# A change to a kernel

A Trainium2 kernel in raw Bass. Each change is traced through the code before it is run; then its result is given, and at the end why.

## The inputs

The reference program's inputs, by name, type and shape:

~~~text
L0_attn_hidden_states: float32 [16, 256, 128]
L0_attn_Wq: float32 [128, 128]
L0_attn_bq: float32 [128]
L0_attn_Wk: float32 [128, 128]
L0_attn_bk: float32 [128]
L0_attn_Wv: float32 [128, 128]
L0_attn_bv: float32 [128]
L0_attn_W1: float32 [128, 128]
L0_attn_b1: float32 [128]
L0_attn_W2: float32 [128, 16]
L0_attn_b2: float32 [16]
L0_ffn_router_w: float32 [32, 128]
L0_ffn_router_bias: float32 [32]
L0_ffn_gate_w: float32 [32, 128, 128]
L0_ffn_up_w: float32 [32, 128, 128]
L0_ffn_down_w: float32 [32, 128, 128]
L0_ffn_sgate_w: float32 [512, 128]
L0_ffn_sup_w: float32 [512, 128]
L0_ffn_sdown_w: float32 [128, 512]
L1_attn_ln1_g: float32 [128]
L1_attn_ln1_b: float32 [128]
L1_attn_ln2_g: float32 [128]
L1_attn_ln2_b: float32 [128]
L1_attn_time_decay: float32 [128]
L1_attn_time_first: float32 [128]
L1_attn_time_mix_k: float32 [128]
L1_attn_time_mix_v: float32 [128]
L1_attn_time_mix_r: float32 [128]
L1_attn_att_Wk: float32 [128, 128]
L1_attn_att_Wv: float32 [128, 128]
L1_attn_att_Wr: float32 [128, 128]
L1_attn_att_Wo: float32 [128, 128]
L1_attn_cm_k: float32 [128]
L1_attn_cm_r: float32 [128]
L1_attn_ffn_Wk: float32 [512, 128]
L1_attn_ffn_Wr: float32 [128, 128]
L1_attn_ffn_Wv: float32 [128, 512]
L1_ffn_shared_w1: float32 [512, 128]
L1_ffn_shared_w2: float32 [128, 512]
L1_ffn_experts_w1: float32 [8, 512, 128]
L1_ffn_experts_w2: float32 [8, 128, 512]
L1_ffn_gate_w: float32 [8, 128]
~~~

## The kernel

This version passes the check below. Parts that the changes do not touch are left out, as marked.

~~~python
import itertools
from contextlib import ExitStack
import numpy as np
import concourse.bass as bass
from concourse import mybir
F32 = mybir.dt.float32
F32R = mybir.dt.float32r
BF16 = mybir.dt.bfloat16
I32 = mybir.dt.int32
ALU = mybir.AluOpType
ACT = mybir.ActivationFunctionType
AX = mybir.AxisListType
P = 128
NB, T = 16, 256
TILES = NB * T // P
GROUPS = 8
TPG = TILES // GROUPS
# ... lines 18 to 20 left out
N = TILES * P
# ... lines 22 to 75 left out
def build(nc, a, out):
    top = ExitStack()
    with top:
# ... lines 79 to 90 left out
        def plain_semaphore(name):
# ... lines 92 to 105 left out
        h_tok = keep("h_tok", N)
# ... lines 107 to 196 left out
        with ExitStack() as s:
            x_loaded = [semaphore("x_loaded") for _ in range(XPARTS)]
            made = semaphore("constants_made")
            with nc.Block() as block:
                @block.sync
                def _(sp):
                    per = NB // XPARTS
                    for i in range(XPARTS):
                        sp.dma_start(x_tok[:, i * per * T:(i + 1) * per * T].rearrange("p (b u c) -> p b u c", u=TPB, c=P),
# ... lines 206 to 226 left out
def attention0(nc, a, env):
    x_tok, y_tok, h_tok = env["x_tok"], env["y_tok"], env["h_tok"]
    ident, ones = env["ident"], env["ones"]
    phase = ExitStack()
    with phase:
# ... lines 232 to 243 left out
        with ExitStack() as s:
            def tb(name, cols, dt=F32, rows=P):
                return s.enter_context(nc.sbuf_tensor(name, [rows, cols], dt))
            sem = lambda n: env["semaphore"](n)
# ... lines 248 to 256 left out
            rows_fm = {"q": h_tok, "k": y_tok}
# ... lines 258 to 277 left out
            with nc.Block() as block:
                @block.sync
                def _(sp):
                    for n in w:
                        sp.dma_start(w[n][:, :], a[n]).then_inc(weights, 16)
                    for n in b:
                        sp.dma_start(b[n][:, :], a[n]).then_inc(weights, 16)
                    for i, n in enumerate("qk"):
                        sp.dma_start(w_qk[:, i * P:(i + 1) * P], a["W" + n]).then_inc(weights, 16)
                        sp.dma_start(b_qk[:, i * P:(i + 1) * P],
                                     a["b" + n].rearrange("c o -> o c").partition_broadcast(P)).then_inc(weights, 16)
                    sp.wait_ge(cleared, FROM + 4)
                    for r in range(2):
                        sp.dma_start(w2[:, r * HR:r * HR + HEADS], a["W2"]).then_inc(weights, 16)
                        sp.dma_start(b2[r * HR:r * HR + HEADS, :], a["b2"]).then_inc(weights, 16)
                    for rows, done in zip(env["sorted_rows"], env["rows_cleared"]):
                        for x in rows:
                            sp.dma_start(x.rearrange("(p n) c -> p n c", p=P),
# ... lines 296 to 305 left out
                def _(pe):
                    env["transposes"](pe, h_tok, ps[6:8], rows_ready, fm_ps, fm_sb, range(GPH))
                    pe.wait_ge(weights, FROM + WLOADS * 16)
                    hf = h_fm[:, :].rearrange("p (b t l) -> p l b t", t=HI, l=LO)
                    for half in range(2):
# ... lines 311 to 322 left out
                        if not half:
                            env["transposes"](pe, h_tok, ps[6:8], rows_ready, fm_ps, fm_sb, range(GPH, GROUPS))
# ... lines 325 to 395 left out
                def _(dve):
# ... lines 397 to 414 left out
                    def normed(g):
                        for t in range(g * TPG, (g + 1) * TPG):
                            last = nc.vector.tensor_scalar(h_tok[:, t * P:(t + 1) * P], x_tok[:, t * P:(t + 1) * P],
# ... lines 418 to 490 left out
            sem = lambda n: env["semaphore"](n)
# ... lines 492 to 785 left out
def routed(nc, a, env, layer):
    x_tok, y_tok, h_tok, ident = (env[n] for n in ("x_tok", "y_tok", "h_tok", "ident"))
    stats, mean, rstd, spread = (env[n] for n in ("stats", "mean", "rstd", "spread"))
    gated = layer == 0
    E, K, SH, WE = ((E0, K0, SH0, WE0), (E1, K1, CH1, WE1))[layer]
    pre = f"e{layer}_"
    LW = E + 8
    NP, PT, GPP = 2, TILES // 2, GROUPS // 2
    PE_COLS = PT * E
    JT = -(-(K * PT + E - 1) // TPG) * TPG
    JQ = JT // TPG
    QUADS = NP * JQ
    ROWS = JT * P
    SU = GROUPS * SH
    XB, YB, GB, LAG = 4, 4, 4 if gated else 5, 9 if gated else 6
# ... lines 801 to 805 left out
    assert ROWS == (ROWS0, ROWS1)[layer]
    ys = [nc.dram_tensor(f"{pre}ys{i}", (ROWS, P), F32, kind="Internal").ap() for i in range(1 if gated else NP)]
    if gated:
        assert ROWS == ROWS0
        ys.append(env["ys0"])
    OVER = NP - 1 if gated else NP
    RUNS = ((0, JQ), (JQ, QUADS)) if gated else ((0, QUADS),)
    sem = lambda n: env["semaphore"](pre + n)
    plain = lambda n: env["plain_semaphore"](pre + n)
    with ExitStack() as s:
        def tb(name, cols, dt=F32, rows=P):
            return s.enter_context(nc.sbuf_tensor(pre + name, [rows, cols], dt))
        def bank(name, n=1):
            return s.enter_context(nc.psum_tensor(pre + "ps_" + name, [P, n * GW], F32))
        SPLIT = (("sgate0", SH * P), ("sup0", SH * P)) if gated else (("sw1", SH * P),)
        w_hi = {n: tb(n + "_hi", c, F32R) for n, c in SPLIT}
        w_lo = {n: tb(n + "_lo", c, F32R) for n, c in SPLIT}
        w_down = tb("w_down", SH * P)
        w_all = tb("w_all", E * WE)
        router, bias = tb("router", E), tb("bias", E) if gated else None
        if gated:
            scale_y, shift_y, shift_x = tb("scale_y", TILES), tb("shift_y", TILES), tb("shift_x", TILES)
        else:
            scale_y, shift_y, shift_x = env["scale_y1"], env["shift_y1"], env["shift_x1"]
        ADDED, SCALED, NORMED = (0, 0, 0) if gated else (GPP, 2, 2)
        logits, left = tb("logits", PT * LW), tb("left", PT * LW)
        best, chosen, total = tb("best", PT * 8), tb("chosen", PT * 8), tb("total", PT)
        mask = tb("mask", PE_COLS, BF16)
        later, ones_bf = tb("later", P, BF16), tb("ones_bf", P, BF16)
        flow, one_row = tb("flow", PE_COLS), tb("one_row", E)
        count, padded, ends, base = (tb(n, E) for n in ("count", "padded", "ends", "base"))
        upto = tb("upto", PE_COLS)
        tile_start, below, owner = tb("tile_start", 1), tb("below", E), tb("owner", 1)
        gates, places = tb("gates", TILES * E), tb("places", TILES * E)
        place8 = tb("place8", TILES * 8)
        rows_of = env["rows_of0"] if gated else tb("rows_of", TILES * K, I32)
        tile_cols = tb("tile_cols", NP * JT, I32, rows=1)
        pick, weight = tb("pick", PE_COLS), env["weight0"] if gated else tb("weight", K * TILES)
        HB, TB = 4, 2 if gated else 3
        hidden, h_turned = ([tb(f"{n}{i}", GW) for i in range(k)] for n, k in (("hidden", HB), ("h_turned", TB)))
        x_rows = [tb(f"x_rows{i}", GW) for i in range(XB)]
        w_stage = x_rows[:len(SPLIT)]
        OWN = 4 if gated else GROUPS
        h_hi, h_lo = ([tb(f"{n}{i}", GW, F32R) for i in range(OWN)] for n in ("h_hi", "h_lo"))
        h_fm = [tb(f"h_fm{i}", GW) for i in range(OWN)]
        with ExitStack() as lent:
            def early(name, dt=F32):
                return [lent.enter_context(nc.sbuf_tensor(f"{pre}{name}{g}", [P, GW], dt)) for g in range(OWN, GROUPS)]
            h_hi, h_lo, h_fm = h_hi + early("h_hi", F32R), h_lo + early("h_lo", F32R), h_fm + early("h_fm")
        y_rows = [tb(f"y_rows{i}", GW) for i in range(YB)]
        got = [tb(f"got{i}", K * P) for i in range(GB)]
        if gated:
            x_turned = [tb(f"x_turned{i}", GW) for i in range(2)]
        else:
            x_hi, x_lo = ([tb(f"{n}{i}", GW, F32R) for i in range(2)] for n in ("x_hi", "x_lo"))
            w_low = tb("w_low", E * CH1 * P, F32R)
            low_cols = tb("low_cols", NP * JT, I32, rows=1)
            up_rounded, up_lo, up_made, x_rest = map(sem, ("up_rounded", "up_lo", "up_made", "x_rest"))
        L = logits[:, :].rearrange("p (t e) -> p t e", e=LW)
        R = left[:, :].rearrange("p (t e) -> p t e", e=LW)
        B = best[:, :].rearrange("p (t e) -> p t e", e=8)
        C = chosen[:, :].rearrange("p (t e) -> p t e", e=8)
        M = mask[:, :].rearrange("p (t e) -> p t e", e=E)
        G = gates[:, :].rearrange("p (t e) -> p t e", e=E)
        PL = places[:, :].rearrange("p (t e) -> p t e", e=E)
        P8 = place8[:, :].rearrange("p (t e) -> p t e", e=8)
        if gated:
            ps_gu = [bank(f"gu{i}", 2) for i in range(2)]
            ring = [bank(f"ring{i}") for i in range(4)]
            ps_t, ps_l, ps_count, ps_sum = ring[0], ring[1], ring[2], [ring[3], ring[0]]
        else:
            ps_up, ps_hh, ps_yy = ([bank(f"{n}{i}") for i in range(2)] for n in ("up", "h", "y"))
            ps_x, ps_l = [bank("x")], bank("l")
            ps_t, ps_count, ps_sum = ps_x[0], ps_hh[0], ps_yy
        small, big, staged = map(sem, ("small", "big", "staged"))
        hi_made, lo_made, constants = map(sem, ("hi_made", "lo_made", "constants"))
        y_scaled, y_normed, x_added, x_scaled = map(sem, ("y_scaled", "y_normed", "x_added", "x_scaled"))
        stats_own, root_own, hi_sb, table_read = map(sem, ("stats_own", "root_own", "hi_sb", "table_read"))
        h_ready, fm_ps, fm_sb, lo_sb, logit_ps, logit_sb = map(
            sem, ("h_ready", "fm_ps", "fm_sb", "lo_sb", "logit_ps", "logit_sb"))
        shifted, exped, mask_ready, counted, summed, ranked, placed, owner_ready, owner_ps = map(
            sem, ("shifted", "exped", "mask_ready", "counted", "summed", "ranked", "placed", "owner_ready", "owner_ps"))
        dve_own, gate_ps, up_ps, silu_ready, hidden_ready, sum_ps, sum_out = map(
            sem, ("dve_own", "gate_ps", "up_ps", "silu_ready", "hidden_ready", "sum_ps", "sum_out"))
        scattered = [plain(f"scattered{i}") for i in range(GROUPS)]
        loaded = [sem(f"loaded{i}") for i in range(XB)]
        stored = [sem(f"stored{i}") for i in range(YB)]
        gathered = [plain(f"gathered{i}") for i in range(GB)]
        x_ps, x_sb, first_ps, t_silu, t_hidden, h_ps, h_sb, y_ps, y_sb = map(
            sem, ("x_ps", "x_sb", "first_ps", "t_silu", "t_hidden", "h_ps", "h_sb", "y_ps", "y_sb"))
        combined, own = sem("combined"), sem("own")
        c_loaded = sem("c_loaded") if gated else None
        normed, x_ready = sem("normed"), sem("x_ready")
        x_stats_done = sem("x_stats_done") if gated else sem("out_stored")
        def bank_h(n):
            return ring[3 * (n + TURN_H) % 4] if gated else ps_hh[n % 2]
        def bank_x(n):
            return ring[(3 * (n - TURN_X) + 1) % 4] if gated else ps_x[0]
        def bank_y(n):
            return ring[(3 * (n + DOWN) + 2) % 4] if gated else ps_yy[n % 2]
        def up_part(e):
            return w_all[:, e * WE:e * WE + CH1 * P]
        def tile(x, t):
            return x[:, t * P:(t + 1) * P]
        def group(x, g):
            return x[:, g * GW:(g + 1) * GW]
        with nc.Block() as block:
            @block.sync
            def _(sp):
                sp.dma_start(router[:, :], a["router" if gated else "gate_w1"]).then_inc(small, 16)
                if gated:
                    sp.dma_start(bias[:, :], a["router_bias"].partition_broadcast(P)).then_inc(small, 16)
                for i, (n, c) in enumerate(SPLIT):
                    sp.dma_start(w_stage[i][:, :], a[n]).then_inc(staged, 16)
                sp.dma_start(w_down[:, :], a["sdown0" if gated else "sw2"]).then_inc(big, 16)
                WC = E // 4 * WE
                for i in range(4):
                    sp.dma_start(w_all[:, i * WC:(i + 1) * WC],
                                 a["w0" if gated else "w1"][:, i * WC:(i + 1) * WC]).then_inc(big, 16)
                if gated:
                    for n in RWKV_IN:
                        sp.dma_start(env["c_in"][n][:, :], a[n]).then_inc(c_loaded, 16)
                sp.wait_ge(lo_made, FROM + len(SPLIT))
                def load(n):
                    part, q = divmod(n, JQ)
                    if q == 0:
                        for g in range(part * GPP, (part + 1) * GPP):
                            sp.wait_ge(scattered[g], 16 * TPG * K)
                    if n >= XB:
                        sp.wait_ge(x_ps, FROM + n - XB + 1)
                    sp.dma_start(x_rows[n % XB][:, :].rearrange("p (t c) -> p t c", c=P),
                                 xs[part][q * GW:(q + 1) * GW].rearrange("(t p) c -> p t c", p=P)).then_inc(
                                     loaded[n % XB], 16)
                def store(m):
                    sp.wait_ge(y_sb, FROM + m + 1)
                    sp.dma_start(ys[m // JQ][m % JQ * GW:(m % JQ + 1) * GW].rearrange("(t p) c -> p t c", p=P),
                                 y_rows[m % YB][:, :].rearrange("p (t c) -> p t c", c=P)).then_inc(stored[m % YB], 16)
                for first, end in RUNS:
                    for n in range(first, end + LAG):
                        if n < end:
                            load(n)
                        if n - LAG >= first:
                            store(n - LAG)
                if not gated:
                    for g in range(GROUPS):
                        sp.wait_ge(x_ready, FROM + g + 1)
                        sp.dma_start(env["out"][g * BPG:(g + 1) * BPG].rearrange("b (u p) c -> p b u c", p=P),
                                     group(x_tok, g).rearrange("p (b u c) -> p b u c", u=TPB, c=P)).then_inc(
                                         x_stats_done, 16)
                    sp.wait_ge(x_stats_done, FROM + 16 * GROUPS)
                else:
                    for i in range(YB):
                        sp.wait_ge(stored[i], FROM + 16 * ((QUADS - 1 - i) // YB + 1))
                    sp.wait_ge(c_loaded, FROM + 16 * len(RWKV_IN))
            @block.gpsimd
            def _(pool):
                nc.gpsimd.memset(ones_bf[:, :], 1.0).then_inc(constants, 1)
                nc.gpsimd.memset(later[:, :], -1.0).then_inc(constants, 1)
                nc.gpsimd.memset(one_row[:, :], 1.0).then_inc(constants, 1)
                flow3 = flow[:, :].rearrange("p (e t) -> p e t", t=PT)
                nc.gpsimd.memset(flow3[:, :, 0:1], 0.0).then_inc(constants, 1)
                nc.gpsimd.memset(flow3[:, :, 1:PT], 1.0).then_inc(constants, 1)
                nc.gpsimd.iota(tile_start[:, 0:1], pattern=[[P * P, 1]], base=0, channel_multiplier=P,
                               allow_small_or_imprecise_dtypes=True).then_inc(constants, 1)
                pool.wait_ge(constants, FROM + 6)
                nc.gpsimd.affine_select(out=later[:, :], in_=later[:, :], compare_op=ALU.is_ge, fill=0.0, base=0,
                                        pattern=[[-1, P]], channel_multiplier=1).then_inc(constants, 1)
                for i, (n, c) in enumerate(SPLIT):
                    pool.wait_ge(staged, FROM + 16 * len(SPLIT))
                    nc.gpsimd.tensor_copy(w_hi[n][:, :], w_stage[i][:, :]).then_inc(hi_made, 1)
                    pool.wait_ge(hi_made, FROM + i + 1)
                    nc.gpsimd.tensor_tensor(w_lo[n][:, :], w_stage[i][:, :], w_hi[n][:, :].bitcast(F32),
                                            ALU.subtract).then_inc(lo_made, 1)
# ... lines 979 to 984 stand in the diff
                        for k in range(K):
# ... lines 986 to 993 stand in the diff
                        pool.wait_ge(stored[i], FROM + 16 * ((last - 1 - i) // YB + 1))
                    for t in range(part * PT, (part + 1) * PT):
                        if t >= GB:
                            pool.wait_ge(combined, FROM + t - GB + 1)
                        for k in range(K):
                            nc.gpsimd.indirect_dma_start(
                                out=got[t % GB][:, k * P:(k + 1) * P], out_offset=None, in_=ys[part],
                                in_offset=bass.IndirectOffsetOnAxis(ap=rows_of[:, t * K + k:t * K + k + 1], axis=0),
                                bounds_check=ROWS - 1).then_inc(gathered[t % GB], 16)
            @block.tensor
            def _(pe):
                def turn(g):
                    if g >= NORMED:
                        pe.wait_ge(h_ready, FROM + g + 1 - NORMED)
                    pe.wait_ge(fm_sb, FROM + g)
                    for t in range(TPG):
                        last = nc.tensor.transpose(ps_t[:, t * P:(t + 1) * P], tile(h_tok, g * TPG + t), ident[:, :])
                    last.then_inc(fm_ps, 1)
                def route(g):
                    if g == 0:
                        pe.wait_ge(small, FROM + (32 if gated else 16))
                    pe.wait_ge(fm_sb, FROM + g + 1)
                    i = g % GPP
                    if i == 0 and g:
                        pe.wait_ge(owner_ps, FROM + g // GPP)
                        pe.wait_ge(table_read, FROM + g // GPP)
                    for t in range(TPG):
                        last = nc.tensor.matmul(ps_l[:, (i * TPG + t) * E:(i * TPG + t + 1) * E],
                                                h_fm[g][:, t * P:(t + 1) * P], router[:, :], start=True, stop=True)
                    last.then_inc(logit_ps, 1)
                def totals(part):
                    if part == 0:
                        pe.wait_ge(constants, FROM + 7)
                    pe.wait_ge(mask_ready, FROM + part + 1)
                    nc.tensor.matmul(ps_count[:, 0:PE_COLS], ones_bf[:, :], M.rearrange("p t e -> p e t"),
                                     start=True, stop=True).then_inc(counted, 1)
                def ranks(part):
                    pe.wait_ge(summed, FROM + part + 1)
                    nc.tensor.matmul(ps_count[:, 0:PE_COLS], later[:, :], mask[:, :], start=True, stop=True).then_inc(ranked, 1)
                def owners(part):
                    pe.wait_ge(owner_ready, FROM + part + 1)
                    nc.tensor.matmul(ps_l[0:1, 0:P], owner[:, :], ident[:, :], start=True, stop=True).then_inc(owner_ps, 1)
                def products(dst, name, o, g):
                    wh, wl = w_hi[name][:, o:o + P], w_lo[name][:, o:o + P]
                    nc.tensor.matmul(dst, wl, h_hi[g][:, :], start=True, stop=False)
                    nc.tensor.matmul(dst, wh, h_lo[g][:, :], start=False, stop=False)
                    return nc.tensor.matmul(dst, wh, h_hi[g][:, :], start=False, stop=True)
                def shared_first(n):
                    g, i = divmod(n, SH)
                    if n == 0:
                        pe.wait_ge(lo_made, FROM + len(SPLIT))
                    if i == 0:
                        pe.wait_ge(lo_sb, FROM + g + 1)
                    pe.wait_ge(hidden_ready, FROM + max(n - 1, 0))
                    if gated:
                        products(ps_gu[n % 2][:, 0:GW], "sgate0", i * P, g).then_inc(gate_ps, 1)
                        products(ps_gu[n % 2][:, GW:2 * GW], "sup0", i * P, g).then_inc(up_ps, 1)
                    else:
                        products(ps_up[n % 2][:, :], "sw1", i * P, g).then_inc(up_ps, 1)
                def shared_second(n):
                    g, i = divmod(n, SH)
                    if n == 0:
                        pe.wait_ge(big, FROM + 16 * 5)
                    if i == 0:
                        pe.wait_ge(sum_out, FROM + max(g - len(ps_sum) + 1, 0))
                    pe.wait_ge(hidden_ready, FROM + n + 1)
                    for t in range(TPG):
                        last = nc.tensor.matmul(ps_sum[g % len(ps_sum)][:, t * P:(t + 1) * P],
                                                hidden[n % HB][:, t * P:(t + 1) * P], w_down[:, i * P:(i + 1) * P],
                                                start=(i == 0 and t == 0), stop=(i == SH - 1), skip_group_check=True)
                    last.then_inc(sum_ps, 1)
                def unit(n):
                    shared_first(n)
                    if n >= BEHIND:
                        shared_second(n - BEHIND)
                for g in range(GPP + 1):
                    if g < GPP:
                        turn(g)
                    if g:
                        route(g - 1)
# ... lines 1074 to 1142 left out
                def up_wide(n):
                    q, t = divmod(n, TPG)
# ... lines 1145 to 1165 left out
                def down_wide(n):
                    q, t = divmod(n, TPG)
# ... lines 1168 to 1200 left out
            def combine_slot(n):
                if gated:
                    trio, i = divmod(n - JQ - 2, 3)
                    return 2 * trio + i if trio >= 0 and i < 2 and 2 * trio + i < PT else None
                trio, i = divmod(n - JT - 12, 3)
                return 2 * trio + i if trio >= 0 and i < 2 and 2 * trio + i < PT else None
            @block.scalar
            def _(act):
# ... lines 1209 to 1214 left out
                def norm_x(g):
                    if g // 2 >= SCALED:
                        act.wait_ge(x_scaled, FROM + g // 2 + 1 - SCALED)
                    for t in range(g * TPG, (g + 1) * TPG):
                        last = nc.scalar.activation(tile(h_tok, t), tile(x_tok, t), ACT.Identity,
# ... lines 1220 to 1227 left out
                def exps(part):
                    act.wait_ge(shifted, FROM + part + 1)
                    dst = G[:, part * PT:(part + 1) * PT]
# ... lines 1231 to 1334 left out
            def _(dve):
# ... lines 1336 to 1345 left out
                def x_scales(pair):
                    t0, t1 = 2 * pair * TPG, 2 * (pair + 1) * TPG
# ... lines 1348 to 1372 left out
                def logits_in(part):
                    dve.wait_ge(logit_ps, FROM + (part + 1) * GPP)
                    src = ps_l[:, 0:PE_COLS].rearrange("p (t e) -> p t e", e=E)
                    if gated:
                        ins = nc.vector.tensor_tensor(L[:, :, 0:E], src, bias[:, :].unsqueeze(1).broadcast_to([P, PT, E]),
# ... lines 1378 to 1382 left out
                def choose(part):
                    t0, t1 = part * PT, (part + 1) * PT
# ... lines 1385 to 1387 left out
                    for t in range(PT):
# ... lines 1389 to 1392 left out
                    first = B[:, :, 0:1].broadcast_to([P, PT, E])
                    nc.vector.tensor_tensor(g, L[:, :, 0:E], first, ALU.subtract).then_inc(shifted, 1)
                    c.link(nc.vector.tensor_copy(C[:, :, 0:K], B[:, :, 0:K]))
                    for t in range(PT):
# ... lines 1397 to 1402 left out
                def shares(part):
                    g = G[:, part * PT:(part + 1) * PT]
# ... lines 1405 to 1409 left out
                    c.link(nc.vector.tensor_tensor(g, g, total[:, :].unsqueeze(2).broadcast_to([P, PT, E]), ALU.mult))
                def bases(part):
                    dve.wait_ge(counted, FROM + part + 1)
                    here = ps_count[:, 0:PE_COLS]
                    tot = here.rearrange("p (e t) -> p e t", t=PT)
# ... lines 1415 to 1422 left out
                def place(part):
                    t0, t1 = part * PT, (part + 1) * PT
# ... lines 1425 to 1427 left out
                    c.link(nc.vector.tensor_tensor(PL[:, t0:t1], upto[:, :].rearrange("p (e t) -> p t e", t=PT), rank, ALU.add))
# ... lines 1429 to 1432 left out
                    c.link(nc.vector.tensor_scalar(rows_of[:, t0 * K:t1 * K].rearrange("p (t k) -> p t k", k=K),
                                                   P8[:, t0:t1, 0:K], -1.0, None, ALU.add))
# ... lines 1435 to 1445 left out
                def weigh(part):
                    t0, t1 = part * PT, (part + 1) * PT
                    g = G[:, t0:t1]
                    pick3 = pick[:, :].rearrange("p (t e) -> p t e", e=E)
                    for k in range(K):
                        c.link(nc.vector.tensor_tensor(pick3, PL[:, t0:t1], P8[:, t0:t1, k:k + 1].broadcast_to([P, PT, E]),
# ... lines 1452 to 1540 left out
                def combine(t):
                    dve.wait_ge(gathered[t % GB], 16 * K * (t // GB + 1))
                    y = tile(y_tok, t)
                    for k in range(K):
# ... lines 1545 to 1547 left out
                        if k < K - 1:
# ... lines 1549 to 1618 left out
                late = [t for t in range(OVER * PT) if t not in map(combine_slot, range(steps))]
# ... lines 1620 to 1623 left out
                if gated:
                    dve.wait_ge(x_stats_done, FROM + PT)
def rwkv(nc, a, env):
    x_tok, y_tok, h_tok, ident = env["x_tok"], env["y_tok"], env["h_tok"], env["ident"]
# ... lines 1628 to 1632 left out
    with ExitStack() as s:
        def tb(name, cols, dt=F32, rows=P):
            return s.enter_context(nc.sbuf_tensor("c_" + name, [rows, cols], dt))
        def pair(name, cols):
# ... lines 1637 to 1641 left out
        sem = lambda n: env["semaphore"]("c_" + n)
# ... lines 1643 to 1651 left out
        xa, xc = pair("xa", BPG * W1T), pair("xc", BPG * W1T)
        f_mix = {n: tb("f_mix_" + n, GW) for n in "kr"}
        rest = {n: tb("rest_of_" + n, GW) for n in ("cm_k", "cm_r")}
        kvr = {n: pair(n, GW) for n in names}
        peak, gaps = tb("peak", BPG * W1T), tb("gaps", GW)
        turn_at, turn_back = tb("turn_at", 1), tb("turn_back", 1)
        ex = pair("ex", KINDS * GW)
        wkv = pair("wkv", GW)
# ... lines 1660 to 1666 left out
        GPP, PT, GB = GROUPS // 2, TILES // 2, 2 * TPG
# ... lines 1668 to 1693 left out
        def tile(x, g, t):
            return x[:, (g * TPG + t) * P:(g * TPG + t + 1) * P]
        def col(x, g, t):
            return x[:, g * TPG + t:g * TPG + t + 1]
        with nc.Block() as block:
            @block.sync
            def _(sp):
                for n in ("ffn_Wk", "ffn_Wv"):
                    sp.dma_start(mats[n][:, :], a[n]).then_inc(loaded, 16)
                sp.wait_ge(loaded, FROM + 32)
            @block.vector
            def _(dve):
# ... lines 1706 to 1805 left out
                def attended(g):
                    dve.wait_ge(o_ps, FROM + g + 1)
                    dve.wait_ge(h_rows, FROM + g + 1)
                    nc.vector.tensor_tensor(group(h_tok, g), ps_o[:, :], group(h_tok, g), ALU.add).then_inc(o_sb, 1)
                    dve.wait_ge(o_sb, FROM + g + 1)
                    dve.wait_ge(rows2, FROM + g)
                    env["group_stats"](cn, group(h_tok, g), g_stats)
# ... lines 1813 to 1823 left out
                def rows_out(g):
                    dve.wait_ge(prod_ready, FROM + g + 1)
                    nc.vector.scalar_tensor_tensor(group(y_tok, g), prod[:, :], 0.5, group(h_tok, g), ALU.mult,
# ... lines 1827 to 1834 left out
                def gathered_in(j):
                    g = GPP + j
                    for t in range(g * TPG, (g + 1) * TPG):
                        dve.wait_ge(gathered[t % GB], 16 * K0 * ((t - PT) // GB + 1))
# ... lines 1839 to 1874 left out
                def front_y():
                    dve.wait_ge(stats_done, FROM + PT)
                    yield from front_root(stats[:, 0:PT * 6], mean[:, 0:PT], scale_y1[:, 0:PT], spread[:, 0:PT],
                                          shift_y1[:, 0:PT], front_scaled, slice(0, PT))
                def front_x(half):
                    t0, t1 = half * PT // 2, (half + 1) * PT // 2
# ... lines 1881 to 1893 left out
                def second_stream(n):
                    if 0 <= n - 1 < GPP:
                        yield from tail_added(n - 1)
                    if n in (2, 4):
                        yield from row_scales(PT + (n - 2) * TPG, PT + n * TPG)
# ... lines 1899 to 1923 left out
            def _(act):
                nc.scalar.activation(decay[:, :], vec["time_decay"][:, :], ACT.Exp).then_inc(derived, 1)
                def rows_in(g):
# ... lines 1927 to 1931 left out
                    for t in range(TPG):
                        last = nc.scalar.activation(tile(h_tok, g, t), tile(x_tok, g, t), ACT.Identity,
# ... lines 1934 to 1976 left out
                def rows_mid(g):
                    act.wait_ge(scaled2, FROM + g + 1)
                    for t in range(TPG):
                        last = nc.scalar.activation(tile(y_tok, g, t), tile(h_tok, g, t), ACT.Identity,
# ... lines 1981 to 1993 left out
                def front_norm_x(g):
                    act.wait_ge(front_ready, FROM + g // 2 + 1)
                    for t in range(TPG):
                        last = nc.scalar.activation(tile(h_tok, g, t), tile(x_tok, g, t), ACT.Identity,
# ... lines 1998 to 2035 left out
            def _(pool):
                for t in range(PT, TILES):
                    if t - PT >= GB:
                        pool.wait_ge(combined, FROM + ((t - PT - GB) // TPG + 1) * TPG)
                    for k in range(K0):
                        nc.gpsimd.indirect_dma_start(
                            out=got[t % GB][:, k * P:(k + 1) * P], out_offset=None, in_=env["ys0"],
                            in_offset=bass.IndirectOffsetOnAxis(ap=rows_of0[:, t * K0 + k:t * K0 + k + 1], axis=0),
                            bounds_check=ROWS0 - 1).then_inc(gathered[t % GB], 16)
# ... lines 2045 to 2149 left out
~~~

## The check

Each version is built for the chip and then run in the instruction-level simulator with its race detector on. The run must end, and the outputs must be finite and agree with the reference within bounds. A version can fail by a data race, a semaphore race, a deadlock, NaN or inf, wrong values, a read of memory that it has not written, or a refusal by the build. The simulator fills memory that was never written with NaN and refuses most reads of bytes that still belong to an earlier tile.

## Change 1, to the kernel above

~~~diff
--- before.py
+++ after.py
@@ -979,6 +979,11 @@
                 if gated:
                     env["renew_semaphores"](pool)
                 pool.wait_ge(cleared, 16 * NP)
+                def landed_behind(n):
+                    if n % 2 == 0 or n < 3:
+                        return
+                    g, m = divmod(n - 2, TPG * K)
+                    pool.wait_ge(scattered[g], 16 * (m + 1))
                 for part in range(NP):
                     pool.wait_ge(placed, FROM + part + 1)
                     for t in range(part * PT, (part + 1) * PT):
@@ -986,8 +991,7 @@
                             nc.gpsimd.indirect_dma_start(
                                 out=xs[part], out_offset=bass.IndirectOffsetOnAxis(ap=rows_of[:, t * K + k:t * K + k + 1], axis=0),
                                 in_=tile(h_tok, t), in_offset=None, bounds_check=ROWS - 1).then_inc(scattered[t // TPG], 16)
-                        if (t + 1) * K % 8 == 0:
-                            pool.wait_ge(scattered[t // TPG], 16 * K * (t % TPG + 1))
+                            landed_behind(t * K + k)
                 for part in range(OVER):
                     last = (part + 1) * JQ
                     for i in range(YB):
~~~

### Trace

1. Hunk one adds the helper `landed_behind(n)` on the Pool queue: for odd n ≥ 3 it waits on `scattered[g]` at `16 * (m + 1)`, with `g, m = divmod(n - 2, TPG * K)`. Hunk two removes the wait `scattered[t // TPG], 16 * K * (t % TPG + 1)`, taken when `(t + 1) * K % 8 == 0`, and calls the helper after every scatter with n = `t * K + k`. Touched: eight `scattered` semaphores, `xs[part]`, `h_tok`, `rows_of` through DMA reads. No buffer, bank or shape changes.

2. Indices. TILES = 16·256/128 = 32, GROUPS = 8, TPG = 4. K0 and K1 are in lines left out, so group size is S = 4K. The scatter n increments `scattered[t // TPG]`; t // 4 equals n // 4K, so divmod on n−2 names the semaphore which scatter n−2 increments, and m is its rank in that group. Last n is 32K−1; n−2 lies in group 7 whenever S > 2, so no index exceeds 7. The indexing holds.

3. Can the new wait never be met? For n = 3 (S ≥ 4), scatters 0 to 3 are issued before it and the wait is 32 of 64 possible. At the last n, the wait asks for 16·(S−2), of a possible 16·S in group 7. The helper always asks for no more than has been issued ahead on that same queue, so no deadlock comes from it.

4. Is the data still ordered for the consumers? The reader of `xs[part]` is the sync load: `sp.wait_ge(scattered[g], 16 * TPG * K)` for each group of the part when q == 0. That is the full total of each group, so every row has landed before a load. The removed wait was not the one guarding the loads.

5. Does dropping the old wait free `h_tok` or `rows_of` too early? The scatters read `tile(h_tok, t)` and `rows_of[:, t * K + k]`. In `place(part)` the second part writes columns from `t0 * K`, which are different columns. Later writers of the `h_tok` tiles that a scatter has read stand in the next phase, and before that the loads have waited for all eight group totals. This closes on the `sp.wait_ge(scattered[g], ...)` line.

6. What did the removed wait guarantee as a count? At tile t it asked for 16·K·(t % 4 + 1), exactly the sum of every scatter issued so far into that group. No further increment of that semaphore could be outstanding, so only complete landing of all could meet it.

7. What does the new wait ask against what is in flight? Take n = 3: scatters 0, 1, 2 and 3 are all issued into `scattered[0]` when S ≥ 4, with maximum 64; the wait is 32. Scatter 1 is meant. The Trainium skill's DMA page states that SWDGE posts +1 from all 16 engines, which finish independently, and that two DMAs in flight on one semaphore can fill each other's count. So 32 can be reached with some of scatter 0 or 1 missing and some of 2 or 3 present.

8. Does an earlier wait on the same queue exclude that? At n = 5 the wait is 64 with six scatters issued (if S ≥ 6): scatters 4 and 5 can contribute up to 32. The earlier wait at n = 3 only fixed a count of 32, not which DMAs gave it. A middle trip inside a group is alike: two later scatters always compete. Only where n−2 is the last of its group, m + 1 = S, do the later two go to `scattered[g + 1]`, and the wait is exact.

9. Does same-queue order help? The same page says that descriptors of one queue start in order but that later ones do not prove earlier writes, and nothing orders the 16 engines. So the increments of n−1 and n are not ordered with this wait.

10. Is it harmless since nothing reads behind it? The values come out right by step 4. The check, however, counts as a fault a wait that different increments can meet, and this one is such a wait on the first trip. Elsewhere the printed DMA waits take a full total (`small`, `staged`, `big`), or one semaphore per slot (`loaded[n % XB]`, `gathered[t % GB]`).

11. Weighing. Indices, deadlock and data order close. What remains is the partial-count wait at n = 3, present on every schedule, in layer 0 first. The forecast is a semaphore race on `scattered[0]`; the residual doubt is whether the detector takes Pool-queue DMA increments as ordered.

Verdict before the run: it fails with a semaphore race (chance of passing: 21 in 100).

### Result

The version failed with a semaphore race.

~~~text
SemaphoreRace: Pool (I-2800) waits for semaphore $220 e0_scattered0_118 >= 32, which can be met by Pool (I-2788) (incremented it to 16), Pool (I-2791) (incremented it to 32) and also by Pool (I-2794) (incremented it to 48), Pool (I-2797) (incremented it to 64): on hardware the wait may pass after either.
~~~

## Trying a fix

Step 7 found this fault: `e0_scattered0_118 >= 32` is meant for I-2788 and I-2791, but I-2794 and I-2797 can also meet it. This repair keeps later pairs off that semaphore until its wait; rotating each part's four existing semaphores preserves the lag and load totals.

~~~diff
--- before.py
+++ after.py
@@ -983,6 +983,6 @@
                     if n % 2 == 0 or n < 3:
                         return
-                    g, m = divmod(n - 2, TPG * K)
-                    pool.wait_ge(scattered[g], 16 * (m + 1))
+                    half, m = divmod(n // 2 - 1, PT * K // 2)
+                    pool.wait_ge(scattered[half * GPP + m % GPP], 32 * (m // GPP + 1))
                 for part in range(NP):
                     pool.wait_ge(placed, FROM + part + 1)
@@ -991,5 +991,6 @@
                             nc.gpsimd.indirect_dma_start(
                                 out=xs[part], out_offset=bass.IndirectOffsetOnAxis(ap=rows_of[:, t * K + k:t * K + k + 1], axis=0),
-                                in_=tile(h_tok, t), in_offset=None, bounds_check=ROWS - 1).then_inc(scattered[t // TPG], 16)
+                                in_=tile(h_tok, t), in_offset=None, bounds_check=ROWS - 1).then_inc(
+                                    scattered[part * GPP + (t * K + k) // 2 % GPP], 16)
                             landed_behind(t * K + k)
                 for part in range(OVER):
~~~

Each wait now asks for every increment issued into its semaphore; the next pair there is issued only afterwards. A part has 8K pairs over four semaphores, hence 64K increments each, exactly the `16 * TPG * K` which `load` awaits. No semaphore is added. The risk is a left-out reader that takes `scattered[g]` as group g alone, or one that leaned on the removed full drain. No printed line does either, so a pass is likely. Chance of passing: 88 in 100.

The patched version passed the check.

The pass confirms that the rotation satisfies the race detector and that `load` still gets its totals; the patched version was not run on a chip. It cures the fault: each Pool wait takes the full count issued so far into one semaphore while the newest pair increments another. The lag of one pair stays. What it gives up is the meaning of `scattered[g]` as group g alone. The two hunks were tested only together.

## Why change 1 failed

The rule comes from the detector's message, and the Trainium skill's DMA page gives the chip reason: a wait must not be reachable by increments other than the ones it stands for, unless those are ordered after the wait or after the increments it counted. Before the change, the removed wait asked for every scatter issued so far into that semaphore.

On a chip the data looks safe: the failing version's `load` still demands `16 * TPG * K` per group, and no printed line reads data on the strength of the Pool wait alone. Only the throttle is changed. Whether the descriptor ring could overflow is not run and not settled by printed numbers.

The trace in hindsight. The forecast of a semaphore race on `scattered[0]` was right. Step 7 decided it; step 8 showed that earlier waits do not help (n = 5: the wait is 64, with up to 96 issued if S ≥ 6). Steps 3 and 4 hold as well: the last wait, 16·(S−2), follows from n − 2 = 32K − 3, which gives m = 4K − 3.

Step 5's statement that later writers of the `h_tok` tiles that a scatter has read stand in the next phase rests partly on left-out lines. The result settles step 11's doubt: the detector does not take these Pool-queue DMA increments as ordered.

To carry over. When a wait for all issued DMAs becomes a wait for all but the latest few, count the increments already issued on that semaphore. If the total exceeds the awaited value, the wait is safe only where the later increments are ordered after those it counted. Otherwise give the later DMAs another semaphore, issue them after the wait, or wait for the full total.
